# A change to a kernel

A Trainium2 kernel in raw Bass. Each change is traced through the code before it is run; then its result is given, and at the end why.

## The inputs

The reference program's inputs, by name, type and shape:

~~~text
x: float32 [4, 1024, 256]
ctx_1024: float32 [4, 77, 256]
g_xattn: float32 [1]
g_ffn: float32 [1]
L0_xattn_Wq: float32 [256, 256]
L0_xattn_Wk: float32 [256, 256]
L0_xattn_Wv: float32 [256, 256]
L0_xattn_Wo: float32 [256, 256]
L0_xattn_bq: float32 [256]
L0_xattn_bk: float32 [256]
L0_xattn_bv: float32 [256]
L0_xattn_bo: float32 [256]
L0_ffn_Wg: float32 [256, 8]
L0_ffn_W1: float32 [8, 256, 512]
L0_ffn_W2: float32 [8, 512, 256]
~~~

## The kernel

This version passes the check below. Parts that the changes do not touch are left out, as marked.

~~~python
from contextlib import ExitStack
import numpy as np
import concourse.bass as bass
# ... lines 4 to 9 stand in the diff
AX = mybir.AxisListType
P = 128
B, S, D = 4, 1024, 256
KEYS = 77
# ... lines 14 to 19 stand in the diff
HC = H // P
UNITS = 2 * NT
UH = HEADS // 2
UC = UH * KEYS
QH = UH // 2
QC = QH * KEYS
KC = -(-UC // P)
UPAD = KC * P
WIN = 3
VW = DH + 1
HEAD0 = [min(P * i // KEYS, UH - WIN) for i in range(KC)]
GT = 2
NG = NT // GT
# ... lines 33 to 38 stand in the diff
RL = 4
HW = 512
def constants():
    p = np.arange(P)[:, None]
    row = np.arange(P)[None, :]
    head = [(P * i + p) // KEYS for i in range(KC)]
    parts = {
        "ident": p == row,
# ... lines 47 to 57 stand in the diff
        at[name] = (cols, cols + a.shape[1])
        cols += a.shape[1]
    return np.concatenate([a.astype(np.float32) for a in parts.values()], 1), at
def build(nc, x, ctx_in, g_xattn, g_ffn, wq, wk, wv, wo, bq, bk, bv, bo, wg, w1, w2, consts, out):
    _, at = constants()
    x1_dram = nc.dram_tensor("x1_scratch", (N, D), F32).ap()
    xn2_dram = nc.dram_tensor("xn2_scratch", (N, D), F32).ap()
# ... lines 65 to 70 left out
    ctx = ExitStack()
    with ctx:
        def sem(name):
# ... lines 74 to 86 stand in the diff
        with ExitStack() as early:
            ctx_sb = place(early, "ctx_sb", [KEYS, B, D])
# ... lines 89 to 96 left out
        tile_w = place(ctx, "tile_w", [P, CHOICES, NT])
        gather_at = place(ctx, "gather_at", [P, NJ], I32)
        scatter_at = place(ctx, "scatter_at", [P, NJ], I32)
        expert_at = place(ctx, "expert_at", [1, NJ], I32)
        with ExitStack() as a:
# ... lines 102 to 115 left out
            xs = [place(a, f"xs{i}", [P, GT, D]) for i in range(XBUF)]
            xn = place(a, "xn", [P, GT, D])
            xnT = place(a, "xnT", [P, DC, GT * P])
# ... lines 119 to 122 left out
            qTlo = [place(a, f"qTlo{i}", [P, DC, GT * P], F32R) for i in range(2)]
            prob = [place(a, f"prob{i}", [P, UPAD]) for i in range(2)]
            probT = [place(a, f"probT{i}", [P, KC, P]) for i in range(2)]
# ... lines 126 to 132 stand in the diff
            st1 = place(a, "st1", [P, GT, 6])
            mv1 = place(a, "mv1", [P, GT, 2])
            ve1 = place(a, "ve1", [P, GT])
# ... lines 136 to 144 left out
            half = place(a, "half", [P, GT])
        w2lo = place(ctx, "w2lo", [P, E * HC * D], F32R)
        with ExitStack() as r:
# ... lines 148 to 175 stand in the diff
            xgThi = [place(m, f"xgThi{i}", [P, DC, P], F32R) for i in range(2)]
            xgTlo = [place(m, f"xgTlo{i}", [P, DC, P], F32R) for i in range(2)]
            hrelu = place(m, "hrelu", [P, H])
# ... lines 179 to 184 stand in the diff
        y_in = [w[:, i * YW:(i + 1) * YW].bitcast(F32).rearrange("p (t k d) -> p t k d", k=CHOICES, d=D)
                for w in (w1hi, w1lo) for i in range(E * EW // YW)]
        pair = [ctx.enter_context(nc.psum_tensor(f"pair{i}", [P, 2, HW], F32)) for i in range(4)]
        bank = [pair[i // 2][:, i % 2, :] for i in range(8)]
        t_bank = [bank[4], bank[5]]
        v_bank = bank[5][:, 2 * P:]
        shared_bank = [bank[6], bank[7]]
        d_const, d_ctx, d_wk, d_wv, d_wq, d_wo, d_bk, d_bq, d_bv, d_bo, d_gate = (
# ... lines 193 to 199 stand in the diff
        p_init, p_xb, p_wlo = (sem("p_" + n) for n in ("init", "xb", "wlo"))
        p_kblock, p_klo, p_wqo, v_bo, v_bvw, v_ctxT, t_bo, a_wq, a_wo = (
            sem(n) for n in ("p_kblock", "p_klo", "p_wqo", "v_bo", "v_bvw", "v_ctxT", "t_bo", "a_wq", "a_wo"))
        p_own, p_nr1, p_nr2, p_xnT, p_q = (sem("p_" + n) for n in ("own", "nr1", "nr2", "xnT", "q"))
        a_xn, a_xn2, a_xnTf, a_qf = (sem("a_" + n) for n in ("xn", "xn2", "xnTf", "qf"))
        v_bn1, v_bn2, v_max, v_recip, v_ones = (sem("v_" + n) for n in ("bn1", "bn2", "max", "recip", "ones"))
        t_ctx, t_k, t_v = (sem("t_" + n) for n in ("ctx", "k", "v"))
        t_xnT, t_q, t_score, t_probT, t_pv, t_attnT, t_wo, t_xn2T, t_logit = (
            sem("t_" + n) for n in ("xnT", "q", "score", "probT", "pv", "attnT", "wo", "xn2T", "logit"))
        a_tanh, a_ctxT, a_kT, a_khi = (sem("a_" + n) for n in ("tanh", "ctxT", "kT", "khi"))
        a_xnT, a_q, a_exp, a_probT, a_attnT, a_xn2T, a_whi = (
            sem("a_" + n) for n in ("xnT", "q", "exp", "probT", "attnT", "xn2T", "whi"))
        v_init, v_kblock, v_klo, v_vals, v_var1, v_sub, v_attn, v_attnT = (
# ... lines 213 to 219 stand in the diff
        d_ys = [sem(f"d_ys{i}") for i in range(2)]
        d_yin = [sem(f"d_yin{i}") for i in range(NT // CT)]
        d_out = sem("d_out")
# ... lines 223 to 229 stand in the diff
            return t if not odd and 0 <= t < NT else None
        def group_at(s, lead):
            g, off = divmod(s + lead, 2 * GT)
            return g if not off and 0 <= g < NG else None
        attnT_tile = lambda s: tile_at(s, 3)
        wo_tile = lambda s: tile_at(s, 4)
        norm2_stats = lambda s: tile_at(s, 5)
        norm2_apply = lambda s: tile_at(s, 6)
        xn2T_tile = lambda s: tile_at(s, 7)
        logit_tile = lambda s: tile_at(s, 8)
        norm1_stats = lambda s: group_at(s, 9)
# ... lines 241 to 246 stand in the diff
                if s in at_slots:
                    return b * KC + at_slots.index(s)
        def key_step(s):
            for b in range(B):
# ... lines 251 to 253 left out
        def key_split(s):
            step = key_step(s)
            if step and step[0] == 0:
                return step
            step = key_step(s - 1)
            return step if step and step[0] else None
        def weight_piece(s):
            return s // 8 if s % 8 == 2 and 0 <= s // 8 < E else None
# ... lines 262 to 273 stand in the diff
        def key_block(b, c):
            return (kT[:, c, b * KEYS:(b + 1) * KEYS].unsqueeze(1).broadcast_to([P, UH, KEYS]),
                    C("kmask").unsqueeze(2).broadcast_to([P, UH, KEYS]))
        def ctx_copies(c):
            return (ctxT[:, c, :, :].rearrange("p b (r k) -> p b r k", k=KEYS),
                    bank[c][:, 0:B * KEYS].rearrange("p (b k) -> p b k", k=KEYS).unsqueeze(2).broadcast_to([P, B, 3, KEYS]))
# ... lines 280 to 286 stand in the diff
                    sp.wait_ge(d_x1[g % XBUF], 16 * GT * (g // XBUF))
                    sp.wait_ge(a_xn2, GT * (g - XBUF + 1))
                sp.dma_start(xs[g % XBUF][:, :, :], x_rows[:, GT * g:GT * g + GT, :]).then_inc(d_x[g % XBUF], 16)
# ... lines 290 to 303 left out
            for s in SLOTS:
# ... lines 305 to 308 left out
                if t is not None:
                    sp.wait_ge(v_x1, t + 1)
                    sp.dma_start(x1_rows[:, t, :], xs[t // GT % XBUF][:, t % GT, :]).then_inc(d_x1[t // GT % XBUF], 16)
# ... lines 312 to 333 stand in the diff
            for c in range(NT // CT):
                sp.dma_start(y_in[c], y_rows[:, c * CT:(c + 1) * CT, :, :]).then_inc(d_yin[c], 16)
# ... lines 336 to 340 left out
        def _(pool):
# ... lines 342 to 357 left out
            def link(ins):
                own[0] += 1
                ins.then_inc(p_own, 1)
                pool.wait_ge(p_own, own[0])
# ... lines 362 to 366 left out
            for s in SLOTS:
# ... lines 368 to 408 left out
                if k is not None:
                    pool.wait_ge(a_whi, k + 1)
# ... lines 411 to 425 stand in the diff
                pool.indirect_dma_start(xg[j % XG][:, :], None, xn2_dram[:, :],
                                        bass.IndirectOffsetOnAxis(ap=gather_at[:, j:j + 1], axis=0)).then_inc(d_xg[j % XG], 16)
            for j in range(XG - 1):
                gather(j)
            for j in range(NJ):
# ... lines 431 to 436 stand in the diff
        def _(act):
# ... lines 438 to 455 left out
            for s in SLOTS:
# ... lines 457 to 465 left out
                                   ACT.Copy).then_inc(a_probT, 1)
# ... lines 467 to 476 stand in the diff
                    act.wait_ge(t_xn2T, t + 1)
# ... lines 478 to 521 left out
                step = key_split(s)
# ... lines 523 to 531 left out
                k = weight_piece(s)
# ... lines 533 to 540 stand in the diff
            def store_y(j):
                act.wait_ge(t_y, j + 1)
                if j >= 2:
# ... lines 544 to 549 stand in the diff
                    act.wait_ge(t_hT, j + 1)
# ... lines 551 to 568 left out
        def _(pe):
# ... lines 570 to 585 left out
            for c in range(DC):
                for d in range(DC):
                    mm = pe.matmul(bank[2 + c][:, 0:B * KEYS], wk_sb[:, d, c * P:(c + 1) * P],
# ... lines 589 to 592 left out
            for d in range(DC):
                mm = pe.matmul(bank[6][:, 0:D], bv_wide[:, d, :], wo_sb[:, d, :], start=(d == 0), stop=(d == DC - 1))
# ... lines 595 to 597 left out
            shared_n = [0]
# ... lines 599 to 605 stand in the diff
                if u is not None:
# ... lines 607 to 617 left out
                    for j in range(2):
                        js = slice(j * QC, (j + 1) * QC)
                        mm = three_pass(pair[u % 2][:, j, 0:QC],
# ... lines 621 to 624 left out
                if t is not None:
                    take_shared()
# ... lines 627 to 633 stand in the diff
                    take_shared()
                    pe.wait_ge(a_xn2T, t + 1)
                    for c in range(DC):
# ... lines 637 to 642 stand in the diff
                    b = t // (NT // B)
# ... lines 644 to 646 left out
                    for i in range(KC):
                        mm = pe.matmul(v_bank[:, 0:UH * VW], probT[u % 2][:, i, :], vals[:, b, c, i, :],
# ... lines 649 to 651 left out
                if t is not None:
                    take_shared()
                    pe.wait_ge(v_attn, 2 * t + 2)
                    for c in range(DC):
                        mm = pe.transpose(shared_place["attnT", t][:, c * P:(c + 1) * P], attn[:, c * P:(c + 1) * P], ident)
# ... lines 657 to 686 left out
                if n is not None:
# ... lines 688 to 691 left out
                    for d in range(DC):
                        cols = wv_sb[:, d, :].rearrange("p (c h e) -> p c (h e)", c=2, e=DH)
                        mm = pe.matmul(dst, ctxT[:, d, b, at0:at0 + P], cols[:, :, HEAD0[i] * DH:(HEAD0[i] + WIN) * DH],
# ... lines 695 to 697 left out
                if u is not None:
# ... lines 699 to 701 left out
                    for i in range(KC):
                        tb = t_bank[i // 3]
                        if i == 3 and u:
                            pe.wait_ge(v_attn, u)
# ... lines 706 to 723 stand in the diff
            for j in range(-3, NJ + 1):
                if 0 <= j < NJ:
# ... lines 726 to 728 left out
                    for c in range(HC):
                        mm = pe.transpose(bank[2 + j % 2][:, c * P:(c + 1) * P], hsq[j % 2][:, c * P:(c + 1) * P], ident)
# ... lines 731 to 763 left out
        def _(dve):
            own = [0]
            def link(ins):
                own[0] += 1
                ins.then_inc(v_own, 1)
                dve.wait_ge(v_own, own[0])
# ... lines 770 to 781 left out
            dve.tensor_copy(bv_wide[:, :, :], bv_sb[:, :].unsqueeze(2).broadcast_to([P, DC, P])).then_inc(v_bvw, 1)
            dve.wait_ge(d_bo, 16)
            dve.wait_ge(t_bo, 1)
# ... lines 785 to 791 stand in the diff
                    dve.wait_ge(v_sub, u1)
# ... lines 793 to 798 stand in the diff
                    dve.bn_stats(st2[:, :], xs[t2 // GT % XBUF][:, t2 % GT, :]).then_inc(v_bn2, 1)
                if u1 is not None:
# ... lines 801 to 803 left out
                    dve.tensor_tensor(prob[u1 % 2][:, 0:UC].rearrange("p (j h k) -> p j h k", j=2, k=KEYS), scores,
                                      rowmax[:, :].rearrange("p (j h) -> p j h", j=2).unsqueeze(3)
                                      .broadcast_to([P, 2, QH, KEYS]), ALU.subtract).then_inc(v_sub, 1)
                if t2 is not None:
# ... lines 808 to 813 stand in the diff
                    dve.tensor_copy(logits[:, t, :], shared_place["logit", t][:, 0:E]).then_inc(v_logit, 1)
                u = unit(s - 1)
                if u is not None:
                    t, c = divmod(u, 2)
                    dve.wait_ge(t_pv, u + 1)
# ... lines 819 to 824 stand in the diff
                    dve.wait_ge(p_nr1, g)
# ... lines 826 to 829 left out
                if u is not None:
                    dve.wait_ge(v_recip, u + 1)
                    if c == 0 and t:
                        dve.wait_ge(t_attnT, t)
# ... lines 834 to 839 stand in the diff
                    dve.tensor_tensor(attnTlo[:, :, :], shared_place["attnT", t][:, 0:D].rearrange("p (c n) -> p c n", n=P),
                                      attnThi[:, :, :].bitcast(F32), ALU.subtract).then_inc(v_attnT, 1)
# ... lines 842 to 856 left out
                if t is not None:
                    x1 = xs[t // GT % XBUF][:, t % GT, :]
                    dve.wait_ge(t_wo, t + 1)
# ... lines 860 to 865 stand in the diff
                    dve.wait_ge(a_kT, c + 1)
                    dve.wait_ge(v_klo, c)
                    dve.tensor_tensor(kblock[:, :, :], *key_block(0, c), ALU.mult).then_inc(v_kblock, 1)
# ... lines 869 to 975 stand in the diff
                    dve.tensor_tensor(hTlo[j % 2][:, :, :].rearrange("p c n -> p (c n)"), bank[2 + j % 2][:, :],
                                      hThi[j % 2][:, :, :].rearrange("p c n -> p (c n)").bitcast(F32),
                                      ALU.subtract).then_inc(v_hT, 1)
# ... lines 979 to 984 left out
                if 0 <= j + 2 < NJ:
                    i = j + 2
                    dve.wait_ge(a_relu, i + 1)
# ... lines 988 to 994 stand in the diff
                    for i in range(CT):
                        t = c * CT + i
                        ins = dve.scalar_tensor_tensor(out=x1_all[:, t, :], in0=y_in[c][:, i, k, :],
# ... lines 998 to 1022 left out
~~~

## The check

Each version is built for the chip and then run in the instruction-level simulator with its race detector on. The run must end, and the outputs must be finite and agree with the reference within bounds. A version can fail by a data race, a semaphore race, a deadlock, NaN or inf, wrong values, a read of memory that it has not written, or a refusal by the build. The simulator fills memory that was never written with NaN and refuses most reads of bytes that still belong to an earlier tile.

## Change 1, to the kernel above

~~~diff
--- before.py
+++ after.py
@@ -4,6 +4,7 @@
 from concourse import mybir
 F32 = mybir.dt.float32
 F32R = mybir.dt.float32r
+BF16 = mybir.dt.bfloat16
 I32 = mybir.dt.int32
 ALU = mybir.AluOpType
 ACT = mybir.ActivationFunctionType
@@ -14,6 +15,7 @@
 HEADS, DH = 16, 16
 E, H = 8, 512
 EPS = 1e-5
+LOW = -3e38
 N = B * S
 NT = N // P
 DC = D // P
@@ -33,6 +35,7 @@
 GPB = NG // B
 CHOICES = 2
 NJ = (CHOICES * N + E * (P - 1)) // P
+NJE = NJ + NJ % 2
 NC = NT * CHOICES
 XBUF = 5
 XG = 9
@@ -47,11 +50,12 @@
         "before": p < row,
         "kmask": p // DH == np.arange(UH)[None, :],
         "vmask": np.concatenate([head[i] == HEAD0[i] + np.arange(WIN)[None, :] for i in range(KC)], 1),
+        "lowest": E - np.arange(E)[None, :] + 0 * p,
         "iota": row + 0 * p,
-        "token": P * np.arange(NT)[None, :] + p,
-        "spare": CHOICES * N + P * np.arange(NJ)[None, :] + p,
-        "lowest": E - np.arange(E)[None, :] + 0 * p,
-        "full": P * np.arange(NT)[None, :] + 0 * p,
+        "token": P * np.arange(NT)[None, :] + p + 1,
+        "spare": CHOICES * N + P * np.arange(NJ)[None, :] + p + CHOICES,
+        "upto": np.concatenate([np.arange(E)[None, :] <= e for e in range(E)]
+                               + [np.arange(E)[None, :] < e for e in range(E)], 1) + 0 * p,
     }
     at, cols = {}, 0
     for name, a in parts.items():
@@ -74,13 +78,23 @@
             return ctx.enter_context(nc.semaphore(name))
         def place(stack, name, shape, dt=F32):
             return stack.enter_context(nc.sbuf_tensor(name, shape, dt))
-        cst = place(ctx, "cst", [P, consts.shape[1]])
+        cst = place(ctx, "cst", [P, at["iota"][0]])
         C = lambda name: cst[:, at[name][0]:at[name][1]]
         ident = C("ident")
         ones = place(ctx, "ones", [P, P])
         logits = place(ctx, "logits", [P, NT, E])
         gates = place(ctx, "gates", [P, 2])
         tg = place(ctx, "tg", [P, 2])
+        pick = place(ctx, "pick", [P, CHOICES, NT, E], BF16)
+        best = place(ctx, "best", [P, CHOICES, NT])
+        rank = place(ctx, "rank", [P, CHOICES, NT])
+        chosen = place(ctx, "chosen", [P, GT, E])
+        masked = place(ctx, "masked", [P, GT, E])
+        key = place(ctx, "key", [P, GT])
+        both = place(ctx, "both", [P, GT, E])
+        place_te = place(ctx, "place_te", [P, GT, E])
+        placed = place(ctx, "placed", [P, CHOICES, GT, E])
+        count = place(ctx, "count", [P, E])
         w1hi = place(ctx, "w1hi", [P, E * DC * H], F32R)
         w1lo = place(ctx, "w1lo", [P, E * DC * H], F32R)
         EW = DC * H
@@ -126,7 +140,7 @@
             attn = place(a, "attn", [P, D])
             attnThi = place(a, "attnThi", [P, DC, P], F32R)
             attnTlo = place(a, "attnTlo", [P, DC, P], F32R)
-            xn2 = [place(a, f"xn2{i}", [P, D]) for i in range(2)]
+            xn2 = place(a, "xn2", [P, D])
             xn2T = place(a, "xn2T", [P, DC, P])
             rowmax = place(a, "rowmax", [P, UH])
             recip = place(a, "recip", [P, UH])
@@ -148,28 +162,27 @@
             raw2 = [place(r, f"raw2{i}", [P, EW]) for i in range(2)]
             PART = NT // 2
             onehot_row = [place(r, f"onehot_row{i}", [P, PART, P], F32R) for i in range(2)]
-            onehot_tile = [place(r, f"onehot_tile{i}", [P, PART, 2 * NJ], F32R) for i in range(2)]
+            onehot_tile = [place(r, f"onehot_tile{i}", [P, PART, NJE], F32R) for i in range(2)]
+            hit = [place(r, f"hit{i}", [P, PART, NJE]) for i in range(2)]
+            cst2 = place(r, "cst2", [P, consts.shape[1] - at["iota"][0]])
+            C2 = lambda name: cst2[:, at[name][0] - at["iota"][0]:at[name][1] - at["iota"][0]]
             ended = place(r, "ended", [1, NJ, E - 1])
-            TE = [P, NT, E]
-            lgm = place(r, "lgm", TE)
-            prob8 = place(r, "prob8", TE)
-            pick = [place(r, f"pick{i}", TE) for i in range(CHOICES)]
-            count = [place(r, f"count{i}", TE) for i in range(2)]
-            slot_te = place(r, "slot_te", TE)
-            totals = lgm
-            top = place(r, "top", [P, CHOICES, NT])
-            small = place(r, "small", [P, 4, NT])
-            slot = place(r, "slot", [P, CHOICES, NT])
-            slot_i = place(r, "slot_i", [P, NC], I32)
-            srow_i = place(r, "srow_i", [P, NC], I32)
-            stile_i = place(r, "stile_i", [P, NC], I32)
-            srow = place(r, "srow", [P, NC])
-            stile = place(r, "stile", [P, NC])
+            ended_n = place(r, "ended_n", [1, NJ])
+            picked = place(r, "picked", [P, CHOICES * NT, E])
+            rank_i = place(r, "rank_i", [P, NC], I32)
+            row_i = place(r, "row_i", [P, NC], I32)
+            tile_i = place(r, "tile_i", [P, NC], I32)
+            first_of = place(r, "first_of", [P, NC])
+            tile_of = place(r, "tile_of", [P, NC])
+            need_i = [place(r, f"need_i{i}", [P, E], I32) for i in range(2)]
             need = place(r, "need", [P, E])
-            first = [place(r, f"first{i}", [P, E]) for i in range(2)]
-            base = place(r, "base", [P, E])
-            listed = place(r, "listed", [P, 2 * NJ])
-            listf = place(r, "listf", [P, 3, NJ])
+            sums = place(r, "sums", [P, 2 * E, E])
+            bounds = place(r, "bounds", [P, 2 * E])
+            code0 = place(r, "code0", [P, NJ])
+            code = place(r, "code", [P, NJ])
+            second = place(r, "second", [P, NJ])
+            yrow = place(r, "yrow", [P, NJ])
+            empty = place(r, "empty", [P, NJ])
         with ExitStack() as m:
             x1_all = place(m, "x1_all", [P, NT, D])
             xg = [place(m, f"xg{i}", [P, D]) for i in range(XG)]
@@ -179,6 +192,9 @@
             hsq = [place(m, f"hsq{i}", [P, H]) for i in range(2)]
             hThi = [place(m, f"hThi{i}", [P, HC, P], F32R) for i in range(2)]
             hTlo = [place(m, f"hTlo{i}", [P, HC, P], F32R) for i in range(2)]
+            weight8 = place(m, "weight8", [P, NT, E])
+            weighed = place(m, "weighed", [P, CHOICES, NT, E])
+            total = place(m, "total", [P, NT])
             y_sb = [place(m, f"y_sb{i}", [P, D]) for i in range(2)]
             CT = 4
         YW = CT * CHOICES * D
@@ -193,7 +209,7 @@
             sem("d_" + n) for n in ("const", "ctx", "wk", "wv", "wq", "wo", "bk", "bq", "bv", "bo", "gate"))
         d_x = [sem(f"d_x{i}") for i in range(XBUF)]
         d_x1 = [sem(f"d_x1{i}") for i in range(XBUF)]
-        d_xn2 = [sem(f"d_xn2{i}") for i in range(2)]
+        d_xn2 = sem("d_xn2")
         d_raw = [sem(f"d_raw{i}") for i in range(2)]
         d_raw2 = [sem(f"d_raw2{i}") for i in range(2)]
         p_w2lo, a_w2hi = sem("p_w2lo"), sem("a_w2hi")
@@ -213,7 +229,9 @@
             sem("v_" + n) for n in ("init", "kblock", "klo", "vals", "var1", "sub", "attn", "attnT"))
         v_x1, v_var2, v_logit, v_own = (sem("v_" + n) for n in ("x1", "var2", "logit", "own"))
         a_own, a_prob8 = sem("a_own"), sem("a_prob8")
-        v_lgm, v_pick, v_row, v_tile, v_lists = (sem("v_" + n) for n in ("lgm", "pick", "row", "tile", "lists"))
+        v_tile, v_gather, v_lists, v_route, v_places = (
+            sem("v_" + n) for n in ("tile", "gather", "lists", "route", "places"))
+        d_cst2 = sem("d_cst2")
         t_rank, t_list = sem("t_rank"), sem("t_list")
         d_x1all = sem("d_x1all")
         d_xg = [sem(f"d_xg{i}") for i in range(XG)]
@@ -223,7 +241,7 @@
         t_xgT, t_h, t_hT, t_y = (sem("t_" + n) for n in ("xgT", "h", "hT", "y"))
         a_xgT, a_relu, a_hT, a_y = (sem("a_" + n) for n in ("xgT", "relu", "hT", "y"))
         v_xgT, v_hsq, v_hT, v_out = (sem("v_" + n) for n in ("xgT", "hsq", "hT", "out"))
-        SLOTS = range(-9, UNITS + 7)
+        SLOTS = range(-9, UNITS + 14)
         UB = UNITS // B
         def tile_at(s, lag):
             t, odd = divmod(s - lag, 2)
@@ -241,6 +259,7 @@
         norm1_apply = lambda s: group_at(s, 8)
         xnT_group = lambda s: group_at(s, 7)
         q_group = lambda s: group_at(s, 5)
+        count_group = lambda s: group_at(s, -14)
         def value_step(s):
             for b in range(B):
                 at_slots = [-9, -6, -5, -2, -1] if b == 0 else [UB * b - k for k in (10, 7, 6, 3, 2)]
@@ -262,12 +281,27 @@
         def unit(u):
             return u if 0 <= u < UNITS else None
         def shared_steps(s):
-            steps = (("xn2T", xn2T_tile(s)), ("logit", logit_tile(s)), ("attnT", attnT_tile(s)), ("wo", wo_tile(s)),
-                     ("xnT", xnT_group(s)), ("q", q_group(s)), ("value", value_step(s)))
+            steps = (("xn2T", xn2T_tile(s)), ("logit", logit_tile(s)), ("count", count_group(s)),
+                     ("attnT", attnT_tile(s)), ("wo", wo_tile(s)), ("xnT", xnT_group(s)), ("q", q_group(s)), ("value", value_step(s)))
             return [step for step in steps if step[1] is not None]
         shared_order = [step for s in SLOTS for step in shared_steps(s)]
         shared_place = {step: shared_bank[n % 2] for n, step in enumerate(shared_order)}
         drained_by = {"xnT": a_xnTf, "q": a_qf, "attnT": v_attnT, "wo": v_x1, "xn2T": a_xn2T, "logit": v_logit, "value": v_vals}
+        first_steps = ["best0", "equal0", "lowest0", "key0", "pick0"]
+        second_steps = ["masked", "best1", "equal1", "lowest1", "key1", "pick1", "both"]
+        place_steps = [f"{what}{i}" for i in range(GT) for what in ("place", "count")]
+        rank_steps = ["placed", "rank"]
+        def route_plan(s):
+            plan = []
+            for lag, names in ((11, first_steps), (12, second_steps[:4]), (13, second_steps[4:]),
+                               (14, [None, None] + place_steps), (17, rank_steps)):
+                g = group_at(s, -lag)
+                if g is not None:
+                    plan += [name and (name, g) for name in names]
+            return plan
+        route_order = [step for s in SLOTS for step in route_plan(s) if step]
+        routed_at = {step: n + 2 for n, step in enumerate(route_order)}
+        ROUTED = 1 + len(route_order)
         x1_stores = [GT * len(range(i, NG, XBUF)) for i in range(XBUF)]
         def part_of(w, e):
             return w[:, e * EW:(e + 1) * EW]
@@ -280,7 +314,7 @@
         block = ctx.enter_context(nc.Block())
         @block.sync
         def _(sp):
-            sp.dma_start(cst[:, :], consts).then_inc(d_const, 16)
+            sp.dma_start(cst[:, :], consts[:, 0:at["iota"][0]]).then_inc(d_const, 16)
             sp.dma_start(wk_sb[:, :, :], wk.rearrange("(c p) n -> p c n", p=P)).then_inc(d_wk, 16)
             def load_x(g):
                 if g >= XBUF:
@@ -312,22 +346,22 @@
                 t = norm2_apply(s)
                 if t is not None:
                     sp.wait_ge(a_xn2, t + 1)
-                    sp.dma_start(xn2_dram[t * P:(t + 1) * P, :], xn2[t % 2][:, :]).then_inc(d_xn2[t % 2], 16)
+                    sp.dma_start(xn2_dram[t * P:(t + 1) * P, :], xn2[:, :]).then_inc(d_xn2, 16)
                     if t % GT == GT - 1 and t // GT + XBUF < NG:
                         load_x(t // GT + XBUF)
             sp.wait_ge(v_logit, NT)
             sp.wait_ge(p_wlo, E)
-            for i in range(2):
-                sp.wait_ge(d_xn2[i], 16 * (NT // 2))
+            sp.wait_ge(d_xn2, 16 * NT)
             for i in range(XBUF):
                 sp.wait_ge(d_x1[i], 16 * x1_stores[i])
+            sp.dma_start(cst2[:, :], consts[:, at["iota"][0]:]).then_inc(d_cst2, 16)
             for k in range(E):
                 if k >= 2:
                     sp.wait_ge(p_w2lo, k - 1)
                 sp.dma_start(raw2[k % 2][:, :].rearrange("p (c n) -> p c n", c=HC),
                              w2[k].rearrange("(c p) n -> p c n", p=P)).then_inc(d_raw2[k % 2], 16)
             sp.wait_ge(p_w2lo, E)
-            sp.wait_ge(v_lists, 1)
+            sp.wait_ge(v_places, 1)
             sp.dma_start(x1_all[:, :, :], x1_rows).then_inc(d_x1all, 16)
             for i in range(2):
                 sp.wait_ge(d_ys[i], 16 * len(range(i, NJ, 2)))
@@ -411,15 +445,14 @@
                     pool.tensor_tensor(part_of(w1lo, k), raw[k % 2][:, :], part_of(w1hi, k).bitcast(F32),
                                        ALU.subtract).then_inc(p_wlo, 1)
             pool.wait_ge(v_logit, NT)
-            for i in range(2):
-                pool.wait_ge(d_xn2[i], 16 * (NT // 2))
+            pool.wait_ge(d_xn2, 16 * NT)
             for i in range(XBUF):
                 pool.wait_ge(d_x1[i], 16 * x1_stores[i])
             for k in range(E):
                 pool.wait_ge(a_w2hi, k + 1)
                 pool.tensor_tensor(part_of(w2lo, k), raw2[k % 2][:, :], part_of(w2hi, k).bitcast(F32),
                                    ALU.subtract).then_inc(p_w2lo, 1)
-            pool.wait_ge(v_lists, 1)
+            pool.wait_ge(v_gather, 1)
             def gather(j):
                 if j >= XG:
                     pool.wait_ge(t_xgT, j - XG + 1)
@@ -431,6 +464,7 @@
                 if j + XG - 1 < NJ:
                     gather(j + XG - 1)
                 pool.wait_ge(a_y, j + 1)
+                pool.wait_ge(v_lists, 1)
                 pool.indirect_dma_start(y_dram[:, :], bass.IndirectOffsetOnAxis(ap=scatter_at[:, j:j + 1], axis=0),
                                         y_sb[j % 2][:, :], None).then_inc(d_ys[j % 2], 16)
         @block.scalar
@@ -467,10 +501,9 @@
                 t = norm2_apply(s)
                 if t is not None:
                     act.wait_ge(p_nr2, t + 1)
-                    if t >= 2:
-                        act.wait_ge(d_xn2[t % 2], 16 * (t // 2))
-                        act.wait_ge(t_xn2T, t - 1)
-                    act.activation(xn2[t % 2][:, :], xs[t // GT % XBUF][:, t % GT, :], ACT.Identity,
+                    act.wait_ge(d_xn2, 16 * t)
+                    act.wait_ge(t_xn2T, t)
+                    act.activation(xn2[:, :], xs[t // GT % XBUF][:, t % GT, :], ACT.Identity,
                                    bias=nr2[:, 0:1], scale=rs2[:, 0:1]).then_inc(a_xn2, 1)
                 t = xn2T_tile(s)
                 if t is not None:
@@ -533,8 +566,6 @@
                 if k is not None:
                     act.wait_ge(d_raw[k % 2], 16 * (k // 2 + 1))
                     act.activation(part_of(w1hi, k), raw[k % 2][:, :], ACT.Copy).then_inc(a_whi, 1)
-            act.wait_ge(v_lgm, 1)
-            act.activation(prob8[:, :, :], lgm[:, :, :], ACT.Exp).then_inc(a_prob8, 1)
             for k in range(E):
                 act.wait_ge(d_raw2[k % 2], 16 * (k // 2 + 1))
                 act.activation(part_of(w2hi, k), raw2[k % 2][:, :], ACT.Copy).then_inc(a_w2hi, 1)
@@ -544,6 +575,9 @@
                     act.wait_ge(d_ys[j % 2], 16 * (j // 2))
                 act.activation(y_sb[j % 2][:, :], bank[6 + j % 2][:, 0:D], ACT.Copy).then_inc(a_y, 1)
             for j in range(-3, NJ + 1):
+                if j == 3:
+                    act.wait_ge(v_route, ROUTED + 1)
+                    act.activation(weight8[:, :, :], weight8[:, :, :], ACT.Exp).then_inc(a_prob8, 1)
                 if 0 <= j - 2:
                     store_y(j - 2)
                 if 0 <= j < NJ:
@@ -599,7 +633,10 @@
             def take_shared():
                 if shared_n[0] >= 2:
                     what, n = shared_order[shared_n[0] - 2]
-                    pe.wait_ge(drained_by[what], n + 1)
+                    if what == "count":
+                        pe.wait_ge(v_route, routed_at[f"count{GT - 1}", n])
+                    else:
+                        pe.wait_ge(drained_by[what], n + 1)
                 shared_n[0] += 1
             for s in SLOTS:
                 u = unit(s + 2)
@@ -627,7 +664,7 @@
                     pe.wait_ge(a_xn2, t + 1)
                     for c in range(DC):
                         mm = pe.transpose(shared_place["xn2T", t][:, c * P:(c + 1) * P],
-                                          xn2[t % 2][:, c * P:(c + 1) * P], ident)
+                                          xn2[:, c * P:(c + 1) * P], ident)
                     mm.then_inc(t_xn2T, 1)
                 t = logit_tile(s)
                 if t is not None:
@@ -637,6 +674,15 @@
                         mm = pe.matmul(shared_place["logit", t][:, 0:E], xn2T[:, c, :], wg_sb[:, c, :],
                                        start=(c == 0), stop=(c == DC - 1))
                     mm.then_inc(t_logit, 1)
+                g = count_group(s)
+                if g is not None:
+                    take_shared()
+                    pe.wait_ge(v_route, routed_at["both", g])
+                    pickf = both[:, :, :].rearrange("p t e -> p (t e)")
+                    for i, rows_of in enumerate((C("before"), ones[:, :])):
+                        mm = pe.matmul(shared_place["count", g][:, i * GT * E:(i + 1) * GT * E], rows_of, pickf,
+                                       start=True, stop=True)
+                    mm.then_inc(t_rank, 1)
                 u = unit(s - 1)
                 if u is not None:
                     t, c = divmod(u, 2)
@@ -706,18 +752,14 @@
                         mm = pe.transpose(tb[:, (i % 3) * P:(i % 3 + 1) * P], prob[u % 2][:, i * P:(i + 1) * P], ident)
                         if i in (2, KC - 1):
                             mm.then_inc(t_probT, 1)
-            pe.wait_ge(v_pick, 1)
-            pickf = slot_te[:, :, :].rearrange("p t e -> p (t e)")
-            pe.matmul(bank[0][:, 0:NT * E], C("before"), pickf, start=True, stop=True)
-            pe.matmul(bank[1][:, 0:NT * E], ones[:, :], pickf, start=True, stop=True).then_inc(t_rank, 1)
             for q in range(NC // PART):
                 pe.wait_ge(v_tile, q + 1)
                 for i in range(PART):
                     n = q * PART + i
-                    mm = pe.matmul(bank[2 + n // NT][:, 0:2 * NJ], onehot_row[q % 2][:, i, :], onehot_tile[q % 2][:, i, :],
+                    mm = pe.matmul(bank[2 + n // NT][:, 0:NJE], onehot_row[q % 2][:, i, :], onehot_tile[q % 2][:, i, :],
                                    start=(n % NT == 0), stop=(n % NT == NT - 1))
                 mm.then_inc(t_list, 1)
-            pe.wait_ge(v_lists, 1)
+            pe.wait_ge(v_places, 1)
             pe.wait_ge(p_wlo, E)
             pe.wait_ge(p_w2lo, E)
             expert = [None] * NJ
@@ -785,7 +827,48 @@
             dve.wait_ge(a_tanh, 1)
             link(dve.tensor_tensor(bo_sb[:, :], bank[6][:, 0:D], bo_sb[:, :], ALU.add))
             dve.tensor_scalar(bo_sb[:, :], bo_sb[:, :], tg[:, 0:1], None, ALU.mult).then_inc(v_bo, 1)
+            def route_step(name, g):
+                ts = slice(g * GT, (g + 1) * GT)
+                kind, i = (name[:-1], int(name[-1])) if name[-1].isdigit() else (name, 0)
+                over_e = lambda a: a.unsqueeze(2).broadcast_to([P, GT, E])
+                values = masked[:, :, :] if i else logits[:, ts, :]
+                if kind == "best":
+                    return dve.tensor_reduce(best[:, i, ts], values, AX.X, ALU.max)
+                if kind == "equal":
+                    return dve.tensor_tensor(chosen[:, :, :], values, over_e(best[:, i, ts]), ALU.is_equal)
+                if kind == "lowest":
+                    return dve.tensor_tensor(chosen[:, :, :], chosen[:, :, :],
+                                             C("lowest").unsqueeze(1).broadcast_to([P, GT, E]), ALU.mult)
+                if kind == "key":
+                    return dve.tensor_reduce(key[:, :], chosen[:, :, :], AX.X, ALU.max)
+                if kind == "pick":
+                    return dve.tensor_tensor(pick[:, i, ts, :], chosen[:, :, :], over_e(key[:, :]), ALU.is_equal)
+                if kind == "masked":
+                    return dve.scalar_tensor_tensor(out=masked[:, :, :], in0=pick[:, 0, ts, :], scalar=LOW,
+                                                    in1=logits[:, ts, :], op0=ALU.mult, op1=ALU.add)
+                if kind == "both":
+                    dve.wait_ge(t_rank, g)
+                    return dve.tensor_tensor(both[:, :, :], pick[:, 0, ts, :], pick[:, 1, ts, :], ALU.add)
+                counts = shared_place["count", g][:, 0:2 * GT * E].rearrange("p (i t e) -> p i t e", i=2, e=E)
+                if kind == "place":
+                    dve.wait_ge(t_rank, g + 1)
+                    return dve.tensor_tensor(place_te[:, i, :], counts[:, 0, i, :], count[:, :], ALU.add)
+                if kind == "count":
+                    return dve.tensor_tensor(count[:, :], counts[:, 1, i, :], count[:, :], ALU.add)
+                if kind == "placed":
+                    return dve.tensor_tensor(placed[:, :, :, :], pick[:, :, ts, :], place_te[:, :, :].unsqueeze(1)
+                                             .broadcast_to([P, CHOICES, GT, E]), ALU.mult)
+                if kind == "rank":
+                    return dve.tensor_reduce(rank[:, :, ts], placed[:, :, :, :], AX.X, ALU.add)
+            dve.memset(count[:, :], 0.0).then_inc(v_route, 1)
             for s in SLOTS:
+                plan = route_plan(s)
+                def route_one():
+                    if plan and plan[0]:
+                        dve.wait_ge(v_route, routed_at[plan[0]] - 1)
+                        route_step(*plan[0]).then_inc(v_route, 1)
+                    if plan:
+                        plan.pop(0)
                 u1 = unit(s + 1)
                 if u1 is not None:
                     dve.wait_ge(t_score, u1 + 1)
@@ -793,6 +876,7 @@
                     scores = pair[u1 % 2][:, :, 0:QC].rearrange("p j (h k) -> p j h k", k=KEYS)
                     dve.tensor_reduce(rowmax[:, :].rearrange("p (j h) -> p j h", j=2), scores, AX.X,
                                       ALU.max).then_inc(v_max, 1)
+                route_one()
                 t2 = norm2_stats(s)
                 if t2 is not None:
                     dve.wait_ge(v_x1, t2 + 1)
@@ -808,6 +892,7 @@
                     dve.wait_ge(v_bn2, t2 + 1)
                     dve.wait_ge(p_nr2, t2)
                     dve.bn_aggr(mv2[:, :], st2[:, :]).then_inc(v_var2, 1)
+                route_one()
                 t = logit_tile(s)
                 if t is not None:
                     dve.wait_ge(t_logit, t + 1)
@@ -819,6 +904,7 @@
                     dve.wait_ge(v_attn, u)
                     pv = v_bank[:, 0:UH * VW].rearrange("p (h e) -> p h e", e=VW)
                     dve.reciprocal(recip[:, :], pv[:, :, DH]).then_inc(v_recip, 1)
+                route_one()
                 g = norm1_stats(s)
                 if g is not None:
                     dve.wait_ge(d_x[g % XBUF], 16 * (g // XBUF + 1))
@@ -834,6 +920,7 @@
                     dve.tensor_tensor(attn[:, c * P:(c + 1) * P].rearrange("p (h e) -> p h e", e=DH),
                                       pv[:, :, 0:DH], recip[:, :].unsqueeze(2).broadcast_to([P, UH, DH]),
                                       ALU.mult).then_inc(v_attn, 1)
+                route_one()
                 t = attnT_tile(s)
                 if t is not None:
                     dve.wait_ge(a_attnT, t + 1)
@@ -860,6 +947,7 @@
                     dve.wait_ge(p_xb, t // GT + 1)
                     dve.scalar_tensor_tensor(out=x1, in0=shared_place["wo", t][:, 0:D], scalar=tg[:, 0:1], in1=x1,
                                              op0=ALU.mult, op1=ALU.add).then_inc(v_x1, 1)
+                route_one()
                 step = key_step(s)
                 if step and step[0] == 0:
                     c = step[1]
@@ -869,107 +957,77 @@
                     dve.wait_ge(a_khi, c + 1)
                     dve.tensor_tensor(klo[0][:, c, :], kblock[:, :, :].rearrange("p h k -> p (h k)"),
                                       khi[0][:, c, :].bitcast(F32), ALU.subtract).then_inc(v_klo, 1)
-            TE = [P, NT, E]
-            over_e = lambda a: a.unsqueeze(2).broadcast_to(TE)
-            over_t = lambda a: a.unsqueeze(1).broadcast_to(TE)
+                while plan:
+                    route_one()
             tt = lambda *a: link(dve.tensor_tensor(*a))
             ts = lambda *a: link(dve.tensor_scalar(*a))
+            dve.wait_ge(v_route, ROUTED)
             dve.wait_ge(v_logit, NT)
             dve.wait_ge(p_wlo, E)
-            for i in range(2):
-                dve.wait_ge(d_xn2[i], 16 * (NT // 2))
+            dve.wait_ge(d_xn2, 16 * NT)
             for i in range(XBUF):
                 dve.wait_ge(d_x1[i], 16 * x1_stores[i])
-            best, second, key, tmp = top[:, 0, :], top[:, 1, :], small[:, 0, :], small[:, 1, :]
-            def choose(values, best_of, chosen):
-                link(dve.tensor_reduce(best_of, values, AX.X, ALU.max))
-                tt(chosen, values, over_e(best_of), ALU.is_equal)
-                tt(chosen, chosen, over_t(C("lowest")), ALU.mult)
-                link(dve.tensor_reduce(key, chosen, AX.X, ALU.max))
-                tt(chosen, chosen, over_e(key), ALU.is_equal)
-            choose(logits[:, :, :], best, pick[0][:, :, :])
-            dve.tensor_tensor(lgm[:, :, :], logits[:, :, :], over_e(best), ALU.subtract).then_inc(v_lgm, 1)
-            dve.wait_ge(v_lgm, 1)
-            link(dve.tensor_reduce(tmp, lgm[:, :, :], AX.X, ALU.min))
-            ts(tmp, tmp, 2.0, -1.0, ALU.mult, ALU.add)
-            tt(count[0][:, :, :], pick[0][:, :, :], over_e(tmp), ALU.mult)
-            tt(count[0][:, :, :], count[0][:, :, :], lgm[:, :, :], ALU.add)
-            choose(count[0][:, :, :], second, pick[1][:, :, :])
-            dve.tensor_tensor(slot_te[:, :, :], pick[0][:, :, :], pick[1][:, :, :], ALU.add).then_inc(v_pick, 1)
-            dve.wait_ge(a_prob8, 1)
-            link(dve.tensor_reduce(small[:, 2, :], prob8[:, :, :], AX.X, ALU.add))
-            link(dve.reciprocal(small[:, 2, :], small[:, 2, :]))
-            tt(prob8[:, :, :], prob8[:, :, :], over_e(small[:, 2, :]), ALU.mult)
-            for k in range(CHOICES):
-                tt(count[1][:, :, :], prob8[:, :, :], pick[k][:, :, :], ALU.mult)
-                link(dve.tensor_reduce(tile_w[:, k, :], count[1][:, :, :], AX.X, ALU.add))
-            tt(small[:, 3, :], tile_w[:, 0, :], tile_w[:, 1, :], ALU.add)
-            ts(small[:, 3, :], small[:, 3, :], 1e-8, None, ALU.add)
-            link(dve.reciprocal(small[:, 3, :], small[:, 3, :]))
-            tt(tile_w[:, :, :], tile_w[:, :, :], small[:, 3, :].unsqueeze(1).broadcast_to([P, CHOICES, NT]), ALU.mult)
-            ts(tile_w[:, :, :], tile_w[:, :, :], tg[:, 1:2], None, ALU.mult)
-            dve.wait_ge(t_rank, 1)
-            of_tile = totals[:, :, :]
-            link(dve.tensor_copy(of_tile.rearrange("p t e -> p (t e)"), bank[1][:, 0:NT * E]))
-            link(dve.tensor_copy(count[0][:, :, :], of_tile))
-            src, dst = count
-            step = 1
-            while step < NT:
-                link(dve.tensor_copy(dst[:, 0:step, :], src[:, 0:step, :]))
-                tt(dst[:, step:, :], src[:, step:, :], src[:, :NT - step, :], ALU.add)
-                src, dst = dst, src
-                step *= 2
-            tt(dst[:, :, :], over_t(src[:, NT - 1, :]), over_e(C("full")), ALU.is_gt)
-            link(dve.tensor_reduce(need[:, :], dst[:, :, :].rearrange("p t e -> p e t"), AX.X, ALU.add))
-            link(dve.tensor_copy(first[0][:, :], need[:, :]))
-            f, f2 = first
-            step = 1
-            while step < E:
-                link(dve.tensor_copy(f2[:, 0:step], f[:, 0:step]))
-                tt(f2[:, step:], f[:, step:], f[:, :E - step], ALU.add)
-                f, f2 = f2, f
-                step *= 2
-            tt(ended[:, :, :], f[0:1, 0:E - 1].unsqueeze(1).broadcast_to([1, NJ, E - 1]),
-               C("iota")[0:1, 0:NJ].unsqueeze(2).broadcast_to([1, NJ, E - 1]), ALU.is_le)
-            link(dve.tensor_reduce(listf[0:1, 0, :], ended[:, :, :], AX.X, ALU.add))
-            ts(expert_at[:, :], listf[0:1, 0, :], float(EW), None, ALU.mult)
-            tt(f2[:, :], f[:, :], need[:, :], ALU.subtract)
-            ts(base[:, :], f2[:, :], float(P), None, ALU.mult)
-            tt(src[:, :, :], src[:, :, :], of_tile, ALU.subtract)
-            tt(src[:, :, :], src[:, :, :], over_t(base[:, :]), ALU.add)
-            tt(src[:, :, :], src[:, :, :], bank[0][:, 0:NT * E].rearrange("p (t e) -> p t e", e=E), ALU.add)
-            for k in range(CHOICES):
-                tt(dst[:, :, :], src[:, :, :], pick[k][:, :, :], ALU.mult)
-                link(dve.tensor_reduce(slot[:, k, :], dst[:, :, :], AX.X, ALU.add))
-            link(dve.tensor_copy(slot_i[:, :], slot[:, :, :].rearrange("p k t -> p (k t)")))
-            ts(srow_i[:, :], slot_i[:, :], P - 1, None, ALU.bitwise_and)
-            ts(stile_i[:, :], slot_i[:, :], P.bit_length() - 1, None, ALU.logical_shift_right)
-            link(dve.tensor_copy(srow[:, :], srow_i[:, :]))
-            link(dve.tensor_copy(stile[:, :], stile_i[:, :]))
+            dve.wait_ge(d_cst2, 16)
+            ts(need_i[0][:, :], count[:, :], float(P - 1), None, ALU.add)
+            ts(need_i[1][:, :], need_i[0][:, :], P.bit_length() - 1, None, ALU.logical_shift_right)
+            link(dve.tensor_copy(need[:, :], need_i[1][:, :]))
+            tt(sums[:, :, :], C2("upto").rearrange("p (n e) -> p n e", e=E),
+               need[:, :].unsqueeze(1).broadcast_to([P, 2 * E, E]), ALU.mult)
+            link(dve.tensor_reduce(bounds[:, :], sums[:, :, :], AX.X, ALU.add))
+            dve.tensor_copy(rank_i[:, :], rank[:, :, :].rearrange("p k t -> p (k t)"))
+            tt(picked[:, :, :], pick[:, :, :, :].rearrange("p k t e -> p (k t) e"),
+               bounds[:, E:2 * E].unsqueeze(1).broadcast_to([P, NC, E]), ALU.mult)
+            dve.tensor_scalar(row_i[:, :], rank_i[:, :], P - 1, None, ALU.bitwise_and)
+            dve.tensor_scalar(tile_i[:, :], rank_i[:, :], P.bit_length() - 1, None, ALU.logical_shift_right)
+            link(dve.tensor_reduce(first_of[:, :], picked[:, :, :], AX.X, ALU.add))
+            tt(tile_of[:, :], first_of[:, :], tile_i[:, :], ALU.add)
             for q in range(NC // PART):
                 ns = slice(q * PART, (q + 1) * PART)
                 if q >= 2:
                     dve.wait_ge(t_list, q - 1)
-                dve.tensor_tensor(onehot_row[q % 2][:, :, :], srow[:, ns].unsqueeze(2).broadcast_to([P, PART, P]),
-                                  C("iota").unsqueeze(1).broadcast_to([P, PART, P]), ALU.is_equal)
-                hit = onehot_tile[q % 2][:, :, NJ:2 * NJ]
-                tt(hit, stile[:, ns].unsqueeze(2).broadcast_to([P, PART, NJ]),
-                   C("iota")[:, 0:NJ].unsqueeze(1).broadcast_to([P, PART, NJ]), ALU.is_equal)
+                hit_ins = dve.tensor_tensor(hit[q % 2][:, :, :], tile_of[:, ns].unsqueeze(2).broadcast_to([P, PART, NJE]),
+                                            C2("iota")[:, 0:NJE].unsqueeze(1).broadcast_to([P, PART, NJE]), ALU.is_equal)
+                own[0] += 1
+                hit_ins.then_inc(v_own, 1)
+                dve.tensor_tensor(onehot_row[q % 2][:, :, :], row_i[:, ns].unsqueeze(2).broadcast_to([P, PART, P]),
+                                  C2("iota").unsqueeze(1).broadcast_to([P, PART, P]), ALU.is_equal)
                 t0 = q * PART % NT
-                dve.tensor_tensor(onehot_tile[q % 2][:, :, 0:NJ], hit.bitcast(F32),
-                                  C("token")[:, t0:t0 + PART].unsqueeze(2).broadcast_to([P, PART, NJ]),
+                dve.wait_ge(v_own, own[0])
+                dve.tensor_tensor(onehot_tile[q % 2][:, :, :], hit[q % 2][:, :, :],
+                                  C2("token")[:, t0:t0 + PART].unsqueeze(2).broadcast_to([P, PART, NJE]),
                                   ALU.mult).then_inc(v_tile, 1)
             dve.wait_ge(t_list, NC // PART)
-            link(dve.tensor_copy(listed[:, :], bank[2][:, 0:2 * NJ]))
-            tok, filled, row = listf[:, 0, :], listf[:, 1, :], listf[:, 2, :]
-            tt(tok, listed[:, 0:NJ], bank[3][:, 0:NJ], ALU.add)
-            tt(filled, listed[:, NJ:2 * NJ], bank[3][:, NJ:2 * NJ], ALU.add)
-            link(dve.scalar_tensor_tensor(out=row, in0=tok, scalar=2.0, in1=bank[3][:, NJ:2 * NJ], op0=ALU.mult, op1=ALU.add))
-            ts(filled, filled, -1.0, 1.0, ALU.mult, ALU.add)
-            tt(filled, filled, C("spare"), ALU.mult)
-            tt(row, row, filled, ALU.add)
-            link(dve.tensor_copy(gather_at[:, :], tok))
-            dve.tensor_copy(scatter_at[:, :], row).then_inc(v_lists, 1)
+            dve.tensor_scalar(second[:, :], bank[3][:, 0:NJ], 0.0, None, ALU.is_gt)
+            link(dve.tensor_copy(code0[:, :], bank[2][:, 0:NJ]))
+            tt(code[:, :], code0[:, :], bank[3][:, 0:NJ], ALU.add)
+            dve.tensor_scalar(gather_at[:, :], code[:, :], -1.0, 0.0, ALU.add, ALU.max).then_inc(v_gather, 1)
+            dve.tensor_scalar(empty[:, :], code[:, :], 0.0, None, ALU.is_equal)
+            link(dve.scalar_tensor_tensor(out=yrow[:, :], in0=code[:, :], scalar=float(CHOICES), in1=second[:, :],
+                                          op0=ALU.mult, op1=ALU.add))
+            tt(empty[:, :], empty[:, :], C2("spare"), ALU.mult)
+            dve.scalar_tensor_tensor(out=scatter_at[:, :], in0=yrow[:, :], scalar=-float(CHOICES), in1=empty[:, :],
+                                     op0=ALU.add, op1=ALU.add).then_inc(v_lists, 1)
+            tt(ended[:, :, :], bounds[0:1, 0:E - 1].unsqueeze(1).broadcast_to([1, NJ, E - 1]),
+               C2("iota")[0:1, 0:NJ].unsqueeze(2).broadcast_to([1, NJ, E - 1]), ALU.is_le)
+            link(dve.tensor_reduce(ended_n[:, :], ended[:, :, :], AX.X, ALU.add))
+            dve.tensor_scalar(expert_at[:, :], ended_n[:, :], float(EW), None, ALU.mult).then_inc(v_places, 1)
+            over_e = lambda a: a.unsqueeze(2).broadcast_to([P, NT, E])
+            def exp_sum():
+                dve.wait_ge(a_prob8, 1)
+                return dve.tensor_reduce(total[:, :], weight8[:, :, :], AX.X, ALU.add)
+            weigh = {0: lambda: dve.tensor_tensor(weight8[:, :, :], logits[:, :, :], over_e(best[:, 0, :]), ALU.subtract),
+                     4: exp_sum,
+                     5: lambda: dve.reciprocal(total[:, :], total[:, :]),
+                     6: lambda: dve.tensor_tensor(weight8[:, :, :], weight8[:, :, :], over_e(total[:, :]), ALU.mult),
+                     7: lambda: dve.tensor_tensor(weighed[:, :, :, :], pick[:, :, :, :], weight8[:, :, :].unsqueeze(1)
+                                                  .broadcast_to([P, CHOICES, NT, E]), ALU.mult),
+                     8: lambda: dve.tensor_reduce(tile_w[:, :, :], weighed[:, :, :, :], AX.X, ALU.add),
+                     9: lambda: dve.tensor_tensor(total[:, :], tile_w[:, 0, :], tile_w[:, 1, :], ALU.add),
+                     10: lambda: dve.tensor_scalar(total[:, :], total[:, :], 1e-8, None, ALU.add),
+                     11: lambda: dve.reciprocal(total[:, :], total[:, :]),
+                     12: lambda: dve.tensor_tensor(tile_w[:, :, :], tile_w[:, :, :],
+                                                   total[:, :].unsqueeze(1).broadcast_to([P, CHOICES, NT]), ALU.mult),
+                     13: lambda: dve.tensor_scalar(tile_w[:, :, :], tile_w[:, :, :], tg[:, 1:2], None, ALU.mult)}
             for j in range(-3, NJ):
                 if 0 <= j:
                     dve.wait_ge(a_hT, j + 1)
@@ -988,7 +1046,11 @@
                     if i >= 2:
                         dve.wait_ge(t_hT, i - 1)
                     dve.tensor_tensor(hsq[i % 2][:, :], bank[i % 2][:, :], hrelu[:, :], ALU.mult).then_inc(v_hsq, 1)
+                if j in weigh:
+                    dve.wait_ge(v_route, ROUTED + sorted(weigh).index(j))
+                    weigh[j]().then_inc(v_route, 1)
             dve.wait_ge(d_x1all, 16)
+            dve.wait_ge(v_route, ROUTED + len(weigh))
             for c in range(NT // CT):
                 dve.wait_ge(d_yin[c], 16)
                 for k in range(CHOICES):
~~~

### Trace

1. Diff in order.
- Constants: adds BF16, LOW, NJE. "lowest" now precedes "iota", "token" and "spare" gain offsets, "upto" replaces "full".
- SBUF: `cst` stops at "iota" and `cst2` holds the rest. `pick` (bf16), `best`, `rank`, `chosen`, `masked`, `key`, `both`, `place_te`, `placed` and `count` become persistent. `xn2` is single, the `r` region is rebuilt, and `weight8`, `weighed`, `total` go in `m`.
- Semaphores: one `d_xn2`; new v_gather, v_route, v_places, d_cst2.
- Slots: SLOTS ends at UNITS + 14, and a "count" step enters the rotation of banks 6 and 7. `route_plan` and `routed_at` are new.
- SP: split constant load, `d_xn2`, wait on v_places. Pool: v_gather before gathers, v_lists before scatters.
- ACT: single `xn2`, and Exp moved to j == 3. PE: count matmuls inside the slots, list matmuls NJE wide.
- DVE: routing steps spread over slots, a new list stage, and the weights computed inside the expert loop.

2. Sizes. N = 4096, NT = 32, NG = 16, UNITS = 64. NJ = 9208 // 128 = 71 and NJE = 72, within the 128 iota columns. A list matmul writes 72 fp32 columns, inside one bank. The count pair writes columns 0:16 and 16:32 of its bank. Each is a single start/stop matmul, so clearing the written-bits loses no data, because nothing accumulates later. Widths are sound.

3. SBUF growth. Persistent additions are near 2 KB per partition (pick 1024, best 256, rank 256, the rest small). `cst` loses 128 + 32 + 71 + 32 columns, about 1 KB, and `xn2` loses 1 KB. The net growth is small, so no sum is needed.

4. Does v_route count correctly? `dve.memset(count...)` brings 1. `routed_at` is n + 2 and the wait is for `routed_at - 1`, so step 0 waits for 1 and leaves 2. ROUTED = 1 + len is the value after the last route step. The last plan is g = 15 at lag 17, s = 77, and `range(-9, 78)` includes it.

5. Does best0 read logits that are complete? Tile 2g+1 is copied at s = 4g+10 and best0 runs at s = 4g+11. For g = 0, slot 10 issues a reciprocal after the copy, and the DVE waits `v_recip, u + 1`; the Trainium skill gives VectorE a strict FIFO queue. For g = 15, slot 70 holds place and count of g = 14 after the copy, and best0 waits on the v_route of count1. Both cases have a later DVE completion behind the copy.

6. Is single `xn2` safe? ACT for t waits `d_xn2, 16 * t` and `t_xn2T, t`, covering the store and the transpose of t-1. PE transposes t-1 at slot 2t+5, before the apply at 2t+6. No two `xn2` stores are in flight at once. This closes.

7. `both` and `place_te`. "both" waits `t_rank, g` before overwriting what matmul g-1 read. Placed(g-1) reads `place_te` at s = 4g+13, and place0(g) overwrites it at 4g+14. This order holds through v_route.

8. Bank rotation, first count slot, s = 14. Steps by `shared_steps(14)`: xn2T none (14-7 odd), logit 3, count 0, attnT none, wo 5, xnT none (21 mod 4 = 1), q none (19 mod 4 = 3). For value, b = 1 has slots 6, 9, 10, 13, 14, so value n = 1*5+4 = 9 falls here. The sequence is logit 3, count 0, wo 5, value 9. take_shared for value waits on the step two back, which is now count 0: `pe.wait_ge(v_route, routed_at[f"count{GT - 1}", n])`, meaning count1 of group 0. Before the change the step two back was logit 3.

9. When does the DVE issue count1 of group 0? Plan at s = 14: `[None, None]`, place0, count0, place1, count1; no other lag fires (3, 2, 1 and -3 are not valid groups). The route_one calls give: after rowmax None, after norm2 None, after reciprocal place0, after the attn multiply count0, after x1 place1. count1 comes from `while plan: route_one()` at the end of the slot. So count1 follows everything the DVE does in slot 14.

10. Does the DVE need value 9 earlier in slot 14? The bank is drained by v_vals. The drain's lines are left out; the long gap 842 to 856 lies between the attnT subtract and the wo drain. The other gaps in the DVE loop sit in the scores block (3 lines) and norm1 (4 lines), too small and inside other work. Could the drain there belong to the next slot, through `value_step(s - 1)`? The earlier rotation answers: slot 14 had logit, wo, value 9 and slot 15 has xn2T 4, attnT 6. PE's attnT 6 therefore waited for value 9's v_vals. In slot 15 the DVE waits `a_attnT, t + 1` before reaching that gap, and a_attnT follows PE's transpose. A drain postponed to slot 15's gap would have hung the passing version. So the printed order places the drain in slot 14, before x1 and before count1.

11. The cycle. DVE in slot 14, at the value drain, waits for t_v of value 9. PE's value 9, after wo 5, waits in take_shared for v_route of count1, group 0. DVE issues count1 only after that drain. Could another engine raise v_route? Only the memset, route steps and the later weigh steps raise it, all on the DVE queue in program order. Could PE issue value 9 before its wait? The bank index for "value" comes from the same rotation, so it must call take_shared. Neither side can move.

12. Do other places matter? PE's count wait for "both" in slot 13 is met, and place0's t_rank wait is met since PE's count precedes PV u = 13. In take_shared, wo 5 in the same slot waits only for logit 3, so those parts run. The same pattern would recur at s = 22 with value 10, and again at s = 26.

13. Tail, briefly. Gathers wait v_gather, scatters v_lists, and the expert loads v_places. `weight8` is written at j = 0 and exponentiated at j = 3 under `ROUTED + 1`, summed after a_prob8. `scatter_at` recovers 2*(token+1)+second-2, and empty rows get spare+2-2. The algebra agrees, but none of it is reached.

14. Weighing. The only finding is the cyclic wait at slot 14: PE value 9 on count1, DVE drain on PE value 9, count1 behind the drain. It does not depend on timing. The remaining doubt is the unprinted position of the drain, which step 10 infers from the passing order. The forecast is a hang in slot 14, before any routing result is used.

Verdict before the run: it deadlocks (chance of passing: 14 in 100).

### Result

The version deadlocked.

~~~text
DeadlockException: Deadlock detected!
simulate(): machine quiescent with 16 timeline(s) still parked — deadlock:
  Core 0: DVE waits for PE, PE waits for DVE.
  Core 0: DVE is stuck at I-11780 (TensorTensor, kernel.py:935): t_v (Sem156) is 9 and must be >= 10. PE I-4127 (Matmult, kernel.py:740) would add 1, but comes 1 instruction after I-4126, where PE is stuck; 10 more instructions would add to it.
  Core 0: PE is stuck at I-4126 (Matmult, kernel.py:740): v_route (Sem194) is 15 and must be >= 17. DVE I-11786 (TensorTensor, kernel.py:855) would add 1, but comes 4 instructions after I-11780, where DVE is stuck; 284 more instructions would add to it.
  Core 0: SP is stuck at I-93 (DMACopy, kernel.py:345): v_x1 (Sem185) is 5 and must be >= 6. DVE I-11783 (TensorScalarPtr, kernel.py:948) would add 1, but comes 2 instructions after I-11780, where DVE is stuck; 26 more instructions would add to it.
  Core 0: PL is stuck at I-452 (EventSemaphore, just before kernel.py:397): v_var2 (Sem186) is 5 and must be >= 6. DVE I-11801 (BNStatsAggregate, kern
~~~

## Trying a fix

Steps 9 to 11 found it: PE at line 740 needs v_route 17 (count1, group 0) but sees 15, while DVE at line 935 needs t_v 10 and sees 9. A repair can issue place1 and count1 before that drain, in every count slot.

~~~diff
--- before.py
+++ after.py
@@ -922,4 +922,6 @@
                                       ALU.mult).then_inc(v_attn, 1)
                 route_one()
+                while plan and count_group(s) is not None:
+                    route_one()
                 t = attnT_tile(s)
                 if t is not None:
~~~

After the attn multiply the DVE now issues place1 and count1, which need only t_rank and earlier route steps, so v_route reaches 17 before the value drain. The PE counts precede its value matmuls and need no later drain. Order and totals of v_route stay the same, and no space is added. The risk is a fault in the list or weighing stage that the early hang hid; the printed waits and overlaps there look sound. Chance of passing: 82 in 100.

The patched version passed the check.

The run confirms that the deadlock is gone and that the list and weighing stages then pass; the patched version was not run on a chip. The patch cures the fault. "in every count slot" asks too much: the count slots that hold a value step are 14, 22, 26, 30, 38, 42 and 46. Of the other nine, slots 18, 34, 50, 54, 58, 62 and 66 hold an x1 update, and there place1 and count1 move ahead of it without need, so that interleaving is given up there too. Slots 70 and 74 hold neither a value step nor an x1 update, and the patch leaves their order as it was.

## Why change 1 failed

The deciding rule is in the code: each engine issues in program order, and take_shared demands the drain of the step two back. Before the change that step was logit 3, which DVE drains earlier in the slot than the value. A chip would hang too, since the waits cannot be satisfied, which the Trainium skill's page on debugging hangs lists as a cause (not run).

The trace in hindsight. The forecast of a deadlock was right, and by the right cause. Steps 8, 9 and 11 decided it, and they hold. Step 10 inferred the place of the value drain from left-out lines, and step 11 inferred that the left-out value code calls take_shared; the message bears both out. Step 12 names slots 22 and 26; the same overlap also falls in slots 30, 38, 42 and 46. The first run reached none of them, and the patched version passes through all of them. Step 3 judged the space too lightly: the 1 KB saved on `xn2` helps only the region `a`, and the step leaves out the 3200 bytes per partition that `weight8`, `weighed` and `total` add to the region `m`. The kernel still built. The tail of step 13 was reached only in the patched version, which passed.

To carry over. When a new step enters a two-bank rotation, the step two back changes for other steps too, so find for each later step the semaphore value it now awaits. Then check that the draining engine reaches that increment before it waits, directly or through another engine, for anything that needs that step.
